# A change to a kernel

A Trainium2 kernel in raw Bass. Each change is traced through the code before it is run; then its result is given, and at the end why.

## The inputs

From the reference program:

~~~python
kernel_name = 'mk_gnn_resnorm_d4_gnn_r64_590b6a'
~~~

The reference program's inputs, by name, type and shape:

~~~text
x: float32 [50000, 256]
src: int32 [25000]
dst: int32 [25000]
edge_type_16: int32 [25000]
edge_type_24: int32 [25000]
edge_weight: float32 [25000]
L0_gnn_W: float32 [256, 512]
L0_gnn_gamma: float32 [256]
L0_gnn_beta: float32 [256]
L1_gnn_W1: float32 [16, 64, 4, 4]
L1_gnn_root1: float32 [256, 256]
L1_gnn_bias1: float32 [256]
L1_gnn_W2: float32 [16, 64, 4, 4]
L1_gnn_root2: float32 [256, 256]
L1_gnn_bias2: float32 [256]
L2_gnn_relation_emb: float32 [24, 256]
L2_gnn_fc_w: float32 [256, 512]
L2_gnn_fc_b: float32 [256]
L3_gnn_W1: float32 [256, 256]
L3_gnn_b1: float32 [256]
L3_gnn_W2: float32 [256, 256]
L3_gnn_b2: float32 [256]
~~~

## The kernel

This version passes the check below. Parts that the changes do not touch are left out, as marked.

~~~python
from contextlib import ExitStack
import numpy as np
import concourse.bass as bass
from concourse import mybir
F32 = mybir.dt.float32
BF16 = mybir.dt.bfloat16
F16 = mybir.dt.float16
I32 = mybir.dt.int32
ALU = mybir.AluOpType
ACT = mybir.ActivationFunctionType
AX = mybir.AxisListType
P = 128
# ... lines 13 to 16 left out
HOP, OCT = 16, 8
# ... lines 18 to 24 left out
ROW = D + 2 * R2
# ... lines 26 to 95 left out
def move_tiles(sp, graph, s, tiles, source, result, target, later=(), lead=0):
# ... lines 97 to 119 left out
    with sp.Fori(0, groups) as g:
        rows = rows_of("store", STORE, g * RING)
        next_rows = {n: rows_of(n, LOAD, (g + 1) * RING + n) for n in leads}
        for k in range(RING):
# ... lines 124 to 129 left out
            sp.dma_start(target[bass.ds(rows[k], P), :], result[:, k, :]).then_inc(s["stored"][k], 16)
# ... lines 131 to 197 left out
class Scatter:
    LISTS = 20
    def __init__(self, pool, sems, target, place, source):
        self.pool, self.sems, self.target, self.place, self.source, self.sent = pool, sems, target, place, source, 0
    def send(self, column):
        part = self.sent // self.LISTS
        if part >= 2 and self.sent % self.LISTS == 0:
            self.pool.wait_ge(self.sems[part % 2], part // 2 * self.LISTS * 16)
        self.pool.indirect_dma_start(self.target, bass.IndirectOffsetOnAxis(ap=self.place[:, column:column + 1], axis=0),
                                     self.source(column), None).then_inc(self.sems[part % 2], 16)
# ... lines 208 to 227 left out
        self.before = sb("before", [P, P], BF16)
        self.not_before = sb("not_before", [P, P], BF16)
def make_constants(nc, c):
    with Phase(nc, "const") as ph:
        made, numbered, spared = ph.sem("made"), ph.sem("numbered"), ph.sem("spared")
        with nc.Block() as block:
# ... lines 234 to 240 left out
            def _(pool):
# ... lines 242 to 253 left out
                for t in (c.ident, c.ident_b):
                    chain.step(pool.affine_select(out=t[:], in_=t[:], compare_op=ALU.not_equal, fill=1.0, base=0,
                                                  pattern=[[-1, P]], channel_multiplier=1))
                chain.step(pool.affine_select(out=c.before[:], in_=c.before[:], compare_op=ALU.is_ge, fill=1.0,
                                              base=0, pattern=[[-1, P]], channel_multiplier=1))
                chain.step(pool.affine_select(out=c.not_before[:], in_=c.not_before[:], compare_op=ALU.is_ge,
                                              fill=0.0, base=0, pattern=[[-1, P]], channel_multiplier=1))
# ... lines 261 to 563 left out
def run_pairs(eng, graph, steps):
    groups = load_groups(eng, graph)
    for n in range(-max(ahead for _, ahead in steps), 0):
        for step, ahead in steps:
            if n + ahead >= 0:
                step(Pair(0, n + ahead))
    with eng.Fori(0, groups) as g:
        for n in range(PAIRS):
            for step, ahead in steps:
                step(Pair(g, n + ahead))
def run_wide_pairs(eng, graph, steps):
    hops = load_hops(eng, graph)
    for n in range(-max(ahead for _, ahead in steps), 0):
        for step, ahead in steps:
            if n + ahead >= 0:
                step(WidePair(0, n + ahead))
    with eng.Fori(0, hops) as g:
        for n in range(RING):
            for step, ahead in steps:
                step(WidePair(g, n + ahead))
class Norm:
# ... lines 585 to 592 left out
    def centre(self, dve, pair):
        dve.tensor_scalar(self.minus_mean[:, pair.both], self.sum[:, pair.both], -1.0 / D, None, ALU.mult)\
            .then_inc(self.centred, 1)
    def square(self, act, pair, values):
        pair.wait(act, self.centred)
        for q, (j, k) in enumerate(pair.each()):
            if self.junk_slots == 4 and q >= 4:
                act.wait_ge(self.squared, j - 3)
            act.activation(self.junk[:, k % self.junk_slots, :], values[:, k, :], ACT.Square, bias=self.minus_mean[:, k:k + 1],
                           accum_out=self.squares[:, k:k + 1]).then_inc(self.squared, 1)
    def spread(self, act, pair, values):
        self.square(act, pair, values)
# ... lines 605 to 610 left out
    def shift(self, dve, pair):
# ... lines 612 to 614 left out
    def apply(self, act, s, pair, result, values, scale=None, done=None):
        pass_wait(act, s, self.shifted, pair.number + 1)
        for _, k in pair.each():
            act.wait_ge(s["stored"][k], (pair.lap + 1) * 16)
            act.activation(result[:, k, 0:D], values[:, k, :], ACT.Identity,
                           scale=(self.scale if scale is None else scale)[:, k:k + 1], bias=self.bias[:, k:k + 1])\
                .then_inc(s["out_ready"] if done is None else done, 1)
def mean_layer(nc, c, graph, w, gamma, beta, eps, x_in, x_both, x_out, relations, edges, records, rel_source, landing):
    with Phase(nc, "l0") as ph:
        gathered = landing.slots(RING)
        agg_t, products, scaled, shifted, summed, result = (
            ph.sb(k, [P, RING, D], F32) for k in ("agg_t", "products", "scaled", "shifted", "summed", "result"))
# ... lines 627 to 638 left out
        with nc.Block() as block:
            @block.sync
            def _(sp):
# ... lines 642 to 654 left out
                with sp.Fori(0, hops) as g:
                    for half in range(2):
# ... lines 657 to 659 left out
                        for k in range(RING):
# ... lines 661 to 663 left out
                            sp.dma_start(x_out[bass.ds(rows[k], P), :], result[:, k, :]).then_inc(s["stored"][k], 16)
# ... lines 665 to 686 left out
            def _(dve):
# ... lines 688 to 699 left out
                def centre_inner(pair):
                    pair.wait_items(dve, s["products"])
                    inner.centre(dve, pair)
# ... lines 703 to 716 left out
                def centre_outer(pair):
                    pair.wait_items(dve, s["summed"])
                    outer.centre(dve, pair)
# ... lines 720 to 725 left out
                run_wide_pairs(dve, graph, ((lambda p: inner.invert(dve, p), 1), (centre_inner, 2), (combine, 1),
                                       (lambda p: outer.invert(dve, p), 0), (lambda p: outer.shift(dve, p), 0),
                                       (accumulate, 5), (centre_outer, 1)))
            @block.scalar
            def _(act):
# ... lines 731 to 735 left out
                run_wide_pairs(act, graph, ((lambda p: outer.spread(act, p, summed), 0),
                                       (lambda p: inner.spread(act, p, products), 2), (take, 3),
                                       (lambda p: outer.apply(act, s, p, result, summed), 0)))
# ... lines 739 to 760 left out
def count_edges_and_message(nc, c, graphs, all_node_rows, relations, records, rel_source, name, blocks, x_in, messages, landing):
# ... lines 762 to 768 left out
    with Phase(nc, name) as ph:
# ... lines 770 to 792 left out
        with nc.Block() as block:
# ... lines 794 to 942 left out
            def _(pe):
# ... lines 944 to 974 left out
                def look_up(g, h):
# ... lines 976 to 994 left out
                for pair in range(PAIRS_ALL):
# ... lines 996 to 1000 left out
                    elif SCANNED <= pair < LOOKED:
                        look_up(pair - SCANNED, (pair - SCANNED) % 2)
# ... lines 1003 to 1009 left out
                with pe.Fori(COUNTED // 2, (groups + 1) // 2) as both:
                    for h in range(2):
                        look_up(both * 2 + h, h)
# ... lines 1013 to 1111 left out
def relation_layer(nc, c, graph, name, root, bias, eps, x_in, messages, x_out, landing, residual=None, project=None):
    with Phase(nc, name) as ph:
# ... lines 1114 to 1116 left out
        result = ph.sb("result", [P, RING, D if project is None else ROW], F32)
# ... lines 1118 to 1133 left out
        norm = Norm(ph, "norm", eps) if residual is not None else None
        both_bias = bias[:].unsqueeze(1).broadcast_to([P, 2, D])
        with nc.Block() as block:
            @block.sync
            def _(sp):
                later = () if residual is None else ((res, residual, s["in_res"], s["res_done"], 4 + 2 * r),)
                move_tiles(sp, graph, s, x, x_in, result, x_out, later, lead=4 + 2 * r)
# ... lines 1141 to 1144 left out
            def _(dve):
# ... lines 1146 to 1148 left out
                def add_up(pair, q):
# ... lines 1150 to 1166 left out
                def add_residual(pair):
                    pass_wait(dve, s, s["res_done"], pair.item + 2)
                    for j, k in pair.each():
                        dve.wait_ge(s["total"], j + 2)
                        dve.scalar_tensor_tensor(summed[:, k, :], total[:, k, :], 1.0, biased[:, k, :], ALU.mult, ALU.add,
                                                 accum_out=norm.sum[:, k:k + 1]).then_inc(s["summed"], 1)
                def centre(pair):
                    pair.wait_items(dve, s["summed"])
                    norm.centre(dve, pair)
                def finish(pair):
                    pair.wait(dve, s["projected"])
                    dve.tensor_copy(result[:, pair.both, D:], ps_p[pair.slot // 2 % 2]).then_inc(s["out_ready"], 2)
# ... lines 1179 to 1183 left out
                if residual is None:
                    steps = [(lambda p: add_up(p, 0), 1), (make_hot, 3), (lambda p: add_up(p, 1), 1), (add_bias, 0)]
                else:
                    steps = [(lambda p: add_up(p, 0), r + 1), (add_bias, r + 2), (lambda p: add_up(p, 1), r + 1), (make_hot, r + 3),
                             (lambda p: norm.invert(dve, p), r), (add_residual, r + 1), (lambda p: norm.shift(dve, p), r),
                             (centre, r + 1)] + ([(finish, 0)] if project is not None else [])
                run_pairs(dve, graph, steps)
            @block.scalar
            def _(act):
# ... lines 1193 to 1197 left out
                def relu(pair):
                    pass_wait(act, s, s["biased"], pair.number + 1)
                    for j, k in pair.each():
                        act.wait_ge(s["stored"][k], (pair.lap + 1) * 16)
                        act.activation(result[:, k, :], biased[:, k, :], ACT.Relu).then_inc(s["out_ready"], 1)
# ... lines 1203 to 1208 left out
                else:
# ... lines 1210 to 1212 left out
                    steps = [(lambda p: norm.spread(act, p, summed), r), (evacuate, r + 4)]
                    steps += [(evacuate_y, 1)] if project is not None else []
                    run_pairs(act, graph, steps + [(lambda p: norm.apply(act, s, p, result, summed, done=applied), r)])
            @block.tensor
            def _(pe):
# ... lines 1218 to 1237 left out
                def turn_y(pair):
                    pe.wait_ge(s["yt"], pair.number + 1)
                    pair.wait_items(pe, s["applied"])
                    for j, k in pair.each():
                        for f in range(2):
                            last = pe.transpose(ps_y[k // 2 % 2][:, k % 2, f * P:(f + 1) * P],
                                                result[:, k, f * P:(f + 1) * P], c.ident[:])
# ... lines 1245 to 1254 left out
def interaction_layer(nc, c, graph, w1, w2, bias, eps, x_in, x_out, landing):
    with Phase(nc, "l3") as ph:
        gathered = landing.slots(RING)
        x, agg_t, x_t, mix_t, biased, leaky, summed, result = (
            ph.sb(k, [P, RING, D], F32) for k in ("x", "agg_t", "x_t", "mix_t", "biased", "leaky", "summed",
                                                  "result"))
# ... lines 1261 to 1272 left out
        norm = Norm(ph, "norm", eps)
        with nc.Block() as block:
            @block.sync
            def _(sp):
                move_tiles(sp, graph, s, x, x_in, result, x_out, lead=2)
# ... lines 1278 to 1281 left out
            def _(dve):
# ... lines 1283 to 1308 left out
                def guard(pair):
# ... lines 1310 to 1315 left out
                def add(pair):
                    pair.wait(dve, s["inverted"])
                    for j, k in pair.each():
                        dve.scalar_tensor_tensor(summed[:, k, :], leaky[:, k, :], inverse[:, k:k + 1], x[:, k, :],
                                                 ALU.mult, ALU.add, accum_out=norm.sum[:, k:k + 1]).then_inc(s["summed"], 1)
                def centre(pair):
                    pair.wait_items(dve, s["summed"])
                    norm.centre(dve, pair)
# ... lines 1324 to 1327 left out
                run_pairs(dve, graph, ((guard, 1), (mix, 3), (invert, 1), (activate, 2), (add, 1),
                                       (lambda p: norm.invert(dve, p), 0), (lambda p: norm.shift(dve, p), 0),
                                       (accumulate, 5), (centre, 1)))
            @block.scalar
            def _(act):
# ... lines 1333 to 1336 left out
                def measure(pair):
                    for j, k in pair.each():
                        act.wait_ge(s["leaky"], j + 1)
                        act.activation(squares[:, k % 2, :], leaky[:, k, :], ACT.Square, accum_out=square_sum[:, k:k + 1])\
                            .then_inc(s["squared"], 1)
                    pair.wait_items(act, s["squared"])
                    act.activation(length[:, pair.both], square_sum[:, pair.both], ACT.Sqrt).then_inc(s["rooted"], 1)
                run_pairs(act, graph, ((lambda p: norm.spread(act, p, summed), 0), (measure, 2), (evacuate, 4),
                                       (lambda p: norm.apply(act, s, p, result, summed), 0)))
# ... lines 1346 to 1377 left out
class InverseRoot:
# ... lines 1379 to 1383 left out
    def guess(self, act, shift, pair):
        pair.wait(act, self.have_v)
        act.activation(self.log[:, pair.both], self.v[:, pair.both], ACT.Ln, scale=float(2 ** LN_SCALE)).then_inc(self.logged, 1)
        pair.wait(act, self.logged)
        act.activation(self.y[:, pair.both], self.log[:, pair.both], ACT.Exp, scale=-0.5, bias=shift[:])\
            .then_inc(self.first, 1)
    def square(self, dve, pair):
        pair.wait(dve, self.first)
        dve.tensor_tensor(self.a[:, pair.both], self.y[:, pair.both], self.y[:, pair.both], ALU.mult).then_inc(self.s_a, 1)
    def weigh(self, dve, pair):
        pair.wait(dve, self.s_a)
        dve.scalar_tensor_tensor(self.b[:, pair.both], self.a[:, pair.both], -0.5, self.v[:, pair.both], ALU.mult, ALU.mult)\
            .then_inc(self.s_b, 1)
    def improve(self, dve, pair):
        pair.wait(dve, self.s_b)
        dve.scalar_tensor_tensor(self.root[:, pair.both], self.b[:, pair.both], 1.5, self.y[:, pair.both], ALU.add, ALU.mult)\
            .then_inc(self.done, 1)
# ... lines 1401 to 1419 left out
def run_octets(eng, graph, steps):
    hops = load_hops(eng, graph)
    for n in range(-max(ahead for _, ahead in steps), 0):
        for step, ahead in steps:
            if n + ahead >= 0:
                step(Octet(0, n + ahead))
    with eng.Fori(0, hops) as g:
        for n in range(2):
            for step, ahead in steps:
                step(Octet(g, n + ahead))
def part(step, n):
    return lambda o: step(o, n)
OWN_FIRST, OWN_LAST = 0, OCT
def attention_hop(nc, c, graph, name, node_rows, w, x_in, x_out, landing, residual=None):
    last_hop = residual is not None
    width = D if last_hop else ROW
    own_pe = OWN_LAST if last_hop else OWN_FIRST
    own_dve = OCT - own_pe
    with Phase(nc, name) as ph:
# ... lines 1439 to 1448 left out
        result = ph.sb("result", [P, HOP, width], F32)
# ... lines 1450 to 1456 left out
        diag = ph.sb("diag", [P, OCT, P], F32) if own_pe else None
# ... lines 1458 to 1501 left out
        inv = InverseRoot(ph, "inv")
        if last_hop:
            norm, inv2 = Norm(ph, "norm", None, HOP), InverseRoot(ph, "inv2")
        with nc.Block() as block:
            @block.sync
            def _(sp):
# ... lines 1508 to 1522 left out
                def load_x(octet):
                    tiles = tiles_of("x", octet, x_in)
                    if octet.after(2):
                        if own_pe:
                            sp.wait_ge(s["agg_done"], octet.item - OCT)
                            sp.sem_inc(s["passed"], 1)
                        if own_dve:
                            sp.wait_ge(s["mixed"], (octet.number - 1) * own_dve)
# ... lines 1531 to 1544 left out
                def store(octet):
                    rows = rows_of("store", STORE, octet)
                    for q in range(OCT):
                        k = octet.base + q
                        sp.wait_ge(s["out_ready"], octet.item + (q + 2))
                        sp.dma_start(x_out[bass.ds(rows[q], P), :], result[:, k, :]).then_inc(s["stored"][k], 16)
# ... lines 1551 to 1587 left out
            def _(pool):
# ... lines 1589 to 1617 left out
                def diagonals(octet):
# ... lines 1619 to 1628 left out
                    pool.tensor_tensor(diag[:, 0:own_pe, :], c.ident[:].unsqueeze(1).broadcast_to([P, own_pe, P]),
                                       guarded[:, octet.half, 0:own_pe].unsqueeze(2).broadcast_to([P, own_pe, P]), ALU.mult)\
# ... lines 1631 to 1633 left out
                for n in range(2 * fixed + 3):
                    gather_fixed(Octet(0, n))
                    if own_pe and n > 0:
                        diagonals(Octet(0, n - 1))
                pool.sem_inc(s["index_copied"], 2 * (2 * fixed + 3))
                with pool.Fori(fixed, hops) as g:
                    for n in range(2):
                        gather(Octet(g, n + 3))
                        if own_pe:
# ... lines 1643 to 1647 left out
            def _(dve):
                dve_regs = [dve.alloc_register(f"{name}_dve_slot_{k}") for k in range(OCT)]
                def find_slots(o):
                    load_slots(dve, dve_regs, o)
                def find_nodes(o):
# ... lines 1653 to 1664 left out
                def scores(o):
# ... lines 1666 to 1677 left out
                def guard(o):
# ... lines 1679 to 1684 left out
                def add_self(o, h):
                    at = slots_of(dve, dve_regs)
                    first, end = halves[h]
                    if first <= own_pe:
                        pass_wait(dve, s, s["guarded"], o.number + 1)
                        pass_wait(dve, s, in_x[o.half], (o.lap + 1) * 16)
                    if h == 0:
                        wait_reuse(o)
                    for j, k in o.each()[max(first, own_pe):end]:
                        q = k % OCT
                        dve.wait_ge(s["agg_done"], o.item + bank_end(q))
                        dve.scalar_tensor_tensor(like_sums(q, z[:, k, :]),
                                                 like_sums(q, x[:, bass.ds(at[q] + o.base, 1), :].rearrange("p k d -> p (k d)")),
                                                 guarded[:, o.half, q:q + 1], sums(q), ALU.mult, ALU.add).then_inc(s["mixed"], 1)
                def add_up(o, h):
                    first, end = halves[h]
                    if h == 0:
                        pass_wait(dve, s, s["shrunk"], o.number + 1)
                        if own_pe:
                            wait_reuse(o)
                    if end > own_pe:
                        pass_wait(dve, s, s["mixed"], o.number * own_dve + end - own_pe)
                    for j, k in o.each()[first:end]:
                        q = k % OCT
                        if q < own_pe and (q == first or bank_end(q - 1) != bank_end(q)):
                            pass_wait(dve, s, s["agg_done"], o.item + bank_end(q))
                        dve.wait_ge(s["added"], j + 1)
                        if q < own_pe:
                            dve.scalar_tensor_tensor(like_sums(q, z[:, k, :]), like_sums(q, z[:, (k - 1) % HOP, :]),
                                                     shrink[:, o.half, q:q + 1], sums(q), ALU.mult, ALU.add).then_inc(s["added"], 1)
                        else:
                            dve.scalar_tensor_tensor(z[:, k, :], z[:, (k - 1) % HOP, :], shrink[:, o.half, q:q + 1], z[:, k, :],
                                                     ALU.mult, ALU.add).then_inc(s["added"], 1)
                def maximum(o):
                    o.wait(dve, s["e_done"])
                    dve.tensor_reduce(peak[:], ps_e[:], AX.X, ALU.max).then_inc(s["peak"], 1)
                    if o.after(1):
                        pass_wait(dve, s, s["wrapped"] if o.half == 0 else s["top"], o.lap if o.half == 0 else o.number)
                    o.wait(dve, s["peak"])
                    dve.tensor_tensor_scan(top[:, o.base + 1:o.base + 1 + OCT], restart[:, bass.ds(o.item, OCT)], peak[:],
                                           top[:, o.base:o.base + 1], ALU.add, ALU.max).then_inc(s["top"], 1)
                    o.wait(dve, s["top"])
                    dve.tensor_tensor(old_top[:], top[:, o.both], restart[:, bass.ds(o.item, OCT)], ALU.add)\
                        .then_inc(s["old_top"], 1)
                    dve.tensor_scalar(below[:, o.half, :], top[:, o.base + 1:o.base + 1 + OCT], -1.0, -FLOOR, ALU.mult, ALU.min)\
                        .then_inc(s["below"], 1)
                    dve.tensor_scalar(empty[:, o.half, :], top[:, o.base + 1:o.base + 1 + OCT], FLOOR, None, ALU.is_le)\
                        .then_inc(s["empty"], 1)
                    o.wait(dve, s["old_top"])
                    dve.tensor_tensor(minus[:, o.half, :], old_top[:], top[:, o.base + 1:o.base + 1 + OCT], ALU.subtract)\
                        .then_inc(s["minus"], 1)
                    if o.half == 1:
                        dve.tensor_copy(top[:, 0:1], top[:, HOP:HOP + 1]).then_inc(s["wrapped"], 1)
                def have_square(o):
                    o.wait_items(dve, s["squared"])
                    dve.tensor_scalar(inv.v[:, o.both], total_sq[:, o.both], TINY, None, ALU.max).then_inc(inv.have_v, 1)
                def add_residual(o):
                    at = slots_of(dve, dve_regs)
                    pass_wait(dve, s, inv.done, o.number + 1)
                    pass_wait(dve, s, in_res[o.half], (o.lap + 1) * 16)
                    for j, k in o.each():
                        dve.wait_ge(s["stored"][k], (o.lap + 1) * 16)
                        dve.scalar_tensor_tensor(result[:, k, :], z[:, k, :], inv.root[:, k:k + 1], res[:, bass.ds(at[k % OCT], 1), :],
                                                 ALU.mult, ALU.add, accum_out=norm.sum[:, k:k + 1]).then_inc(s["summed"], 1)
                def centre(o):
                    o.wait_items(dve, s["summed"])
                    norm.centre(dve, o)
                def have_variance(o):
                    o.wait_items(dve, norm.squared)
                    dve.tensor_scalar(inv2.v[:, o.both], norm.squares[:, o.both], 1.0 / D, EPS, ALU.mult, ALU.add)\
                        .then_inc(inv2.have_v, 1)
                def shift_bias(o):
                    o.wait(dve, inv2.done)
                    dve.tensor_tensor(norm.bias[:, o.both], norm.minus_mean[:, o.both], inv2.root[:, o.both],
                                      ALU.mult).then_inc(norm.shifted, 1)
                for buffer in (z[:, HOP - 1, :], top[:]):
                    dve.memset(buffer, 0.0)
                dve.drain().then_inc(s["zeroed"], 1)
                dve.tensor_scalar(restart[:], graph.keep[:], -2 * MASK, 2 * MASK, ALU.mult, ALU.add).then_inc(s["zeroed"], 1)
                dve.wait_ge(s["zeroed"], 2)
                dve.sem_inc(s["added"], 1)
# ... lines 1766 to 1779 stand in the diff
                def measure(o, first, n):
                    for j, k in o.each()[first:first + n]:
                        act.wait_ge(s["added"], j + 2)
                        act.activation(squares[:, k % OCT, :], z[:, k, 0:D], ACT.Square, accum_out=total_sq[:, k:k + 1])\
                            .then_inc(s["squared"], 1)
                def decay(o):
                    o.wait(act, s["minus"])
                    act.activation(shrink[:, o.half, :], minus[:, o.half, :], ACT.Exp).then_inc(s["shrunk"], 1)
                def chances(o, h):
                    if h == 0:
                        pass_wait(act, s, s["below"], o.number + 1)
                    if o.after(1):
                        act.wait_ge(s["p_turned"], o.number * 2 + (h - 1))
                    for j, k in o.each()[h * 4:h * 4 + 4]:
                        act.activation(chance[:, k % OCT, :], ps_e[:, k % OCT, :], ACT.Exp,
                                       bias=below[:, o.half, k % OCT:k % OCT + 1], accum_out=share[:, k:k + 1])\
                            .then_inc(s["chance"], 1)
                def take_chances(o, h):
                    act.wait_ge(s["p_turned"], o.number * 2 + (h + 1))
                    if o.after(1):
                        pass_wait(act, s, s["agg_done"], o.item + (h * 4 + 4 - OCT))
                    act.copy(hot[:, h * 4:h * 4 + 4, :], ps_e[:, h * 4:h * 4 + 4, :]).then_inc(s["made"], 1)
                def scale_rows(o, h):
                    pass_wait(act, s, inv.done, o.number + 1)
                    for j, k in o.each()[h * 4:h * 4 + 4]:
                        act.wait_ge(s["stored"][k], (o.lap + 1) * 16)
                        act.activation(result[:, k, :], z[:, k, :], ACT.Copy, scale=inv.root[:, k:k + 1])\
                            .then_inc(s["out_ready"], 1)
                def apply(o):
                    pass_wait(act, s, norm.shifted, o.number + 1)
                    for j, k in o.each():
                        act.activation(result[:, k, :], result[:, k, :], ACT.Identity, scale=inv2.root[:, k:k + 1],
                                       bias=norm.bias[:, k:k + 1]).then_inc(s["out_ready"], 1)
# ... lines 1813 to 1825 stand in the diff
                pe_regs = [pe.alloc_register(f"{name}_pe_slot_{k}") for k in range(OCT)]
                own_regs = [pe.alloc_register(f"{name}_pe_own_{k}") for k in range(OCT)]
                def find_slots(o):
                    load_slots(pe, pe_regs, o)
                def find_own(o):
                    load_slots(pe, own_regs, o)
                def wait_sums(o, q):
                    if o.after(1):
                        if q < own_pe:
                            pe.wait_ge(s["added"], o.item + (bank_end(q) + 1 - OCT))
                        else:
                            pe.wait_ge(s["mixed"], (o.number - 1) * own_dve + (bank_end(q) - own_pe))
                def own_rows(o, n):
                    at = slots_of(pe, own_regs)
                    if n == 0:
                        o.wait(pe, s["diag"])
                        pe.wait_ge(in_x[o.half], (o.lap + 1) * 16)
                        pe.sem_inc(s["passed"], 1)
                    for j, k in o.each()[2 * n:min(2 * n + 2, own_pe)]:
                        q = k % OCT
                        wait_sums(o, q)
                        for out, cols in parts_of(q):
                            pe.matmul(out, diag[:, q, :], x[:, bass.ds(at[q] + o.base, 1), cols].rearrange("p k d -> p (k d)"),
                                      start=opens(q), stop=False)
                def aggregate(o, n):
                    if n % 2 == 0:
                        pe.wait_ge(s["made"], o.number * 2 + (n // 2 + 1))
                        pe.wait_ge(in_g[o.half * 2 + n // 2], (o.lap + 1) * 64)
                        pe.sem_inc(s["passed"], 1)
                    for j, k in o.each()[2 * n:2 * n + 2]:
                        q = k % OCT
                        if q >= own_pe:
                            wait_sums(o, q)
                        for out, cols in parts_of(q):
                            last = pe.matmul(out, hot[:, q, :], gathered[:, k, cols], start=(q >= own_pe), stop=(q >= own_pe or closes(q)))
                        last.then_inc(s["agg_done"], 1)
                def spread(o):
                    o.wait(pe, s["score"])
                    o.wait(pe, s["masked"])
                    for h in range(2):
                        first = o.base + h * 4
                        if o.after(1):
                            pe.wait_ge(s["made"], o.number * 2 + (h - 1))
                        pe.matmul(ps_e[:, h * 4:h * 4 + 4, :], c.ident_b[:], mask[:, first:first + 4, :], start=True, stop=False)
                        for q in range(4):
                            last = pe.matmul(ps_e[:, h * 4 + q, :], score[:, first + q:first + q + 1].broadcast_to([P, P]),
                                             c.ident[:], start=False, stop=(q == 3))
                    last.then_inc(s["e_done"], 1)
                def turn_chances(o, h):
                    pe.wait_ge(s["chance"], o.item + h * 4 + 4)
                    for q in range(4):
                        last = pe.transpose(ps_e[:, h * 4 + q, :], chance[:, h * 4 + q, :], c.ident[:])
                    last.then_inc(s["p_turned"], 1)
                def look_up(o):
                    o.wait(pe, s["hot"])
                    pe.wait_ge(in_head[o.half], (o.lap + 1) * 16)
                    if o.after(1):
                        pe.wait_ge(s["both"], o.number)
                    if not last_hop and o.after(2):
                        pe.wait_ge(s["mixed"], (o.number - 1) * own_dve)
                    at = slots_of(pe, pe_regs)
                    pe.matmul(ps_s[:, 0:OCT * R2], c.ident[:], w.heads_bias[:].rearrange("p k r -> p (k r)"), start=True, stop=False)
                    for j, k in o.each():
                        last = pe.matmul(ps_a[:, k % OCT, :], hot_t[:, k, :],
                                         head[:, bass.ds(at[k % OCT] + o.base, 1), :].rearrange("p k r -> p (k r)"),
                                         start=False, stop=(k % OCT == OCT - 1))
                    last.then_inc(s["looked"], 1)
                def fill(o, n):
                    keep_busy(pe, c, ps_spare, n)
                def fill_early(o, n):
                    if o.after(1):
                        pe.wait_ge(s["mixed"], (o.number - 1) * own_dve + (7 - own_pe))
                    keep_busy(pe, c, ps_g[:, 4, 0:TILES + 1], n)
                def fill_late(o, n):
                    if own_pe:
                        pe.wait_ge(s["added"], o.item + 4)
                    else:
# ... lines 1903 to 1919 stand in the diff
        self.heads = sb("heads_w", [P, 2, 2 * R2], F32)
        self.heads_bias = sb("heads_bias", [P, OCT, R2], F32)
        self.l3 = [sb(f"l3_w{k}", [P, 2, D], F32) for k in range(2)]
        self.l3_bias = sb("l3_bias", [P, D], F32)
        self.eps = sb("eps", [P, 1], F32)
        self.shift = sb("shift", [P, 1], F32)
    def hold_first(self, sb):
        self.l0 = sb("l0_w", [P, 4, D], F32)
        self.gamma, self.beta = sb("gamma", [P, D], F32), sb("beta", [P, D], F32)
        self.root = [sb(f"root{k}", [P, 2, D], F32) for k in range(2)]
        self.bias = [sb(f"l1_bias{k}", [P, D], F32) for k in range(2)]
class WeightParts:
    def __init__(self, sb):
        self.fc = sb("fc", [P, 2, 2 * D + 1], F32)
        self.rel = sb("rel", [P, 2, R2], F32)
        self.bias2 = sb("bias2", [P, D], F32)
def load_weights(nc, sp, s_weights, w, parts, a):
    halves = "(b p) o -> p b o"
    loads = ((w.l0[:], a["L0_gnn_W"].rearrange(halves, p=P)),
             (w.root[0][:], a["L1_gnn_root1"].rearrange(halves, p=P)),
             (w.root[1][:], a["L1_gnn_root2"].rearrange(halves, p=P)),
             (w.l3[0][:], a["L3_gnn_W1"].rearrange(halves, p=P)),
             (w.l3[1][:], a["L3_gnn_W2"].rearrange(halves, p=P)),
             (parts.fc[:, :, 0:2 * D], a["L2_gnn_fc_w"].rearrange(halves, p=P)),
             (parts.rel[:], a["L2_gnn_relation_emb"].rearrange(halves, p=P)),
             (w.gamma[:], a["L0_gnn_gamma"].partition_broadcast(P)),
             (w.beta[:], a["L0_gnn_beta"].partition_broadcast(P)),
             (w.bias[0][:], a["L1_gnn_bias1"].partition_broadcast(P)),
             (w.bias[1][:], a["L1_gnn_bias2"].partition_broadcast(P)),
             (w.l3_bias[:], a["L3_gnn_b1"].partition_broadcast(P)),
             (parts.bias2[:], a["L3_gnn_b2"].partition_broadcast(P)))
    for dst, src in loads:
        sp.dma_start(dst, src).then_inc(s_weights, 16)
    with nc.allow_non_contiguous_dma(reason="256 values once"):
        sp.dma_start(parts.fc[:, :, 2 * D:], a["L2_gnn_fc_b"].rearrange("(b p o) -> p b o", p=P, o=1)).then_inc(s_weights, 16)
    return len(loads) + 1
def combine_weights(nc, c, w, parts, graph, records):
    with Phase(nc, "weights") as ph:
        ps_h = ph.ps("h", [P, 2 * D])
        ps_t = ph.ps("t", [P, 2 * D])
        s_in, s_v, s_fc = ph.sem("in"), ph.sem("v"), ph.sem("fc")
        fc, rel = parts.fc, parts.rel
        with nc.Block() as block:
            @block.sync
            def _(sp):
                sp.dma_start(graph.meta[:], records.rearrange("(p i) f -> p i f", p=P)).then_inc(s_in, 16)
                sp.wait_ge(s_in, 16)
            @block.vector
            def _(dve):
                chain = Chain(dve, s_v)
                dve.memset(w.eps[:], EPS)
                dve.memset(w.shift[:], float(np.log(2.0) * LN_SCALE / 2))
                chain.step(dve.tensor_tensor(w.l3_bias[:], w.l3_bias[:], parts.bias2[:], ALU.add))
                dve.wait_ge(s_fc, 1)
                chain.step(dve.tensor_copy(w.heads[:].rearrange("p f r -> p (f r)"), ps_h[:, 0:4 * R2]))
                chain.step(dve.tensor_copy(w.heads_bias[:], ps_t[:, 0:R2].unsqueeze(1).broadcast_to([P, OCT, R2])))
            @block.tensor
            def _(pe):
                for f in range(2):
                    for side in range(2):
                        out = ps_h[:, (f * 2 + side) * R2:(f * 2 + side + 1) * R2]
                        first = (1 - side) * D + f * P
                        for b in range(2):
                            pe.matmul(out, fc[:, b, first:first + P], rel[:, b, :], start=(b == 0), stop=(b == 1))
                for b in range(2):
                    last = pe.matmul(ps_t[:, 0:R2], fc[:, b, 2 * D:].broadcast_to([P, P]), rel[:, b, :], start=(b == 0), stop=(b == 1))
                last.then_inc(s_fc, 1)
def build(nc, a, out):
    def dram(name, shape, dt=F32):
        return nc.dram_tensor(name, shape, dt).ap()
    with ExitStack() as ctx:
        def sb(name, shape, dt):
            return ctx.enter_context(nc.sbuf_tensor(name, shape, dt))
        c, w = Constants(sb), Weights(sb)
        graphs = [Graph(sb, "by_src", False), Graph(sb, "by_dst", True)]
        by_src, by_dst = graphs
        item_records = [dram(f"item_records{o}", (P * ITEMS, FIELDS)) for o in range(2)]
        rel_source = dram("rel_source_rows", (MESSAGES, 1), I32)
        messages = dram("messages", (MESSAGES, D))
        item_rows = [(dram(f"rows_i{o}", (3, ITEMS), I32), dram(f"rows_f{o}", (ITEMS,))) for o in range(2)]
# ... lines 2000 to 2002 left out
        with ExitStack() as first:
            def sb_first(name, shape, dt):
                return first.enter_context(nc.sbuf_tensor(name, shape, dt))
# ... lines 2006 to 2056 left out
~~~

## The check

Each version is built for the chip and then run in the instruction-level simulator with its race detector on. The run must end, and the outputs must be finite and agree with the reference within bounds. A version can fail by a data race, a semaphore race, a deadlock, NaN or inf, wrong values, a read of memory that it has not written, or a refusal by the build. The simulator fills memory that was never written with NaN and refuses most reads of bytes that still belong to an earlier tile.

## Change 1, to the kernel above

~~~diff
--- before.py
+++ after.py
@@ -1766,14 +1766,13 @@
                 dve.sem_inc(s["out_ready"], 1)
                 square, weigh, improve = (lambda o: inv.square(dve, o)), (lambda o: inv.weigh(dve, o)), (lambda o: inv.improve(dve, o))
                 if last_hop:
-                    steps = [(add_residual, 0), (find_slots, 1), (centre, 0), (scores, 2), (part(add_up, 0), 1), (have_variance, 0), (maximum, 2)]
-                    steps += [(part(add_self, 1), 1)] if own_dve else []
-                    steps += [(part(add_up, 1), 1), (find_nodes, 3), (have_square, 1), (lambda o: inv2.square(dve, o), 0),
-                             (lambda o: inv2.weigh(dve, o), 0), (lambda o: inv2.improve(dve, o), 0), (square, 1),
-                             (weigh, 1), (shift_bias, 0), (improve, 1)]
+                    steps = [(add_residual, 0), (centre, 0), (scores, 2), (part(add_up, 0), 1), (maximum, 2), (find_slots, 1),
+                             (part(add_up, 1), 1), (find_nodes, 3), (have_variance, 0), (have_square, 1), (lambda o: inv2.square(dve, o), 0),
+                             (lambda o: inv2.weigh(dve, o), 0), (lambda o: inv2.improve(dve, o), 0), (shift_bias, 0), (square, 1),
+                             (weigh, 1), (improve, 1)]
                 else:
-                    steps = [(scores, 2), (square, 0), (weigh, 0), (improve, 0), (guard, 1), (part(add_self, 0), 1), (part(add_up, 0), 1),
-                             (maximum, 2), (part(add_self, 1), 1), (part(add_up, 1), 1), (find_nodes, 3), (find_slots, 2), (have_square, 1)]
+                    steps = [(part(add_self, 1), 1), (find_nodes, 3), (part(add_up, 0), 1), (part(add_up, 1), 1), (scores, 3), (find_slots, 2),
+                             (guard, 2), (part(add_self, 0), 2), (have_square, 1), (maximum, 3), (square, 1), (weigh, 1), (improve, 1)]
                 run_octets(dve, graph, steps)
             @block.scalar
             def _(act):
@@ -1813,13 +1812,13 @@
                 act.preload_act_table_set("natural_log_exp_and_others")
                 act.wait_ge(s["zeroed"], 2)
                 if last_hop:
-                    steps = [(lambda o: norm.square(act, o, result), 0), (lambda o: measure(o, 0, 4), 1), (lambda o: inv2.guess(act, w.shift, o), 0),
-                             (part(chances, 0), 2), (part(chances, 1), 2), (lambda o: measure(o, 4, 4), 1), (decay, 2),
-                             (lambda o: inv.guess(act, w.shift, o), 1), (part(take_chances, 0), 2), (part(take_chances, 1), 2), (apply, 0)]
+                    steps = [(lambda o: measure(o, 0, 4), 1), (part(chances, 0), 2), (part(chances, 1), 2), (lambda o: measure(o, 4, 4), 1),
+                             (lambda o: inv2.guess(act, w.shift, o), 0), (lambda o: inv.guess(act, w.shift, o), 1), (decay, 2),
+                             (part(take_chances, 0), 2), (apply, 0), (part(take_chances, 1), 2), (lambda o: norm.square(act, o, result), 1)]
                 else:
-                    steps = [(part(scale_rows, 0), 0), (part(scale_rows, 1), 0), (lambda o: measure(o, 0, 3), 1), (part(chances, 0), 2),
-                             (part(chances, 1), 2), (decay, 2), (part(take_chances, 0), 2), (lambda o: measure(o, 3, 5), 1),
-                             (part(take_chances, 1), 2), (lambda o: inv.guess(act, w.shift, o), 1)]
+                    steps = [(decay, 2), (part(scale_rows, 0), 0), (part(scale_rows, 1), 0), (part(take_chances, 1), 2),
+                             (lambda o: measure(o, 0, 3), 1), (lambda o: measure(o, 3, 5), 1), (lambda o: inv.guess(act, w.shift, o), 1),
+                             (part(chances, 0), 3), (part(chances, 1), 3), (part(take_chances, 0), 3)]
                 run_octets(act, graph, steps)
             @block.tensor
             def _(pe):
@@ -1903,17 +1902,14 @@
                         pe.wait_ge(s["mixed"], o.item + 3)
                     keep_busy(pe, c, ps_g[:, 0, 0:TILES + 1], n)
                 if last_hop:
-                    steps = [(find_slots, 3), (find_own, 1), (part(own_rows, 0), 1), (part(aggregate, 0), 1), (part(own_rows, 1), 1)]
-                    steps += [(part(own_rows, 2), 1), (part(aggregate, 1), 1), (part(aggregate, 2), 1), (part(own_rows, 3), 1)] if not own_dve else [
-                              (part(aggregate, 1), 1), (part(aggregate, 2), 1)]
-                    steps += [(spread, 2), (part(aggregate, 3), 1), (part(fill, 8), 2), (part(turn_chances, 0), 2),
-                             (part(turn_chances, 1), 2), (look_up, 3)]
+                    steps = [(find_slots, 3), (find_own, 1), (part(own_rows, 0), 1), (part(own_rows, 1), 1), (part(own_rows, 2), 1),
+                             (part(aggregate, 0), 1), (part(aggregate, 1), 1), (part(own_rows, 3), 1), (spread, 2), (part(aggregate, 2), 1),
+                             (part(aggregate, 3), 1), (part(fill, 4), 2), (part(turn_chances, 0), 2), (look_up, 3), (part(turn_chances, 1), 2)]
                 else:
-                    steps = [(find_slots, 3)]
-                    steps += [(find_own, 1), (part(own_rows, 0), 1), (part(own_rows, 1), 1)] if own_pe else []
-                    steps += [(part(aggregate, 0), 1), (part(aggregate, 1), 1), (part(fill_early, 4), 1), (spread, 2),
-                             (part(aggregate, 2), 1), (part(aggregate, 3), 1), (part(fill_late, 20), 1), (part(turn_chances, 0), 2),
-                             (part(fill_late, 4), 1), (part(turn_chances, 1), 2), (look_up, 3), (part(fill_late, 6), 1)]
+                    steps = [(find_slots, 2)]
+                    steps += [(part(aggregate, 0), 1), (part(aggregate, 1), 1), (look_up, 2), (part(aggregate, 2), 1), (spread, 2),
+                             (part(aggregate, 3), 1), (part(fill_late, 8), 1), (part(turn_chances, 0), 2), (part(fill_late, 4), 1),
+                             (part(turn_chances, 1), 2), (part(fill_late, 4), 1)]
                 run_octets(pe, graph, steps)
 class Weights:
     def __init__(self, sb):
~~~

### Trace

1. Hunks in the diff's order.
   - DVE, last hop: `find_slots` and `have_variance` move later, and `add_self` goes. Aheads stay, and this touches `added`, `norm.squared`, `inv2`.
   - DVE, other hops: `scores` and `maximum` go from 2 to 3, `guard` and `add_self` half 0 from 1 to 2, and `square`, `weigh`, `improve` from 0 to 1.
   - ACT, last hop: reordered, with `norm.square` from 0 to 1, placed last. It touches `result`, `norm.centred`, `norm.squared`.
   - ACT, other hops: both `chances` and `take_chances` 0 at 3, `take_chances` 1 at 2.
   - PE, last hop: `own_rows` moves ahead of `aggregate`, `fill` shrinks, `look_up` precedes `turn_chances` 1.
   - PE, other hops: `find_slots` and `look_up` go from 3 to 2, and the `own_pe` steps and `fill_early` go.

2. Removed conditional steps. With `last_hop`, `own_pe = OWN_LAST` = 8 and `own_dve` = 0, so the old DVE list had no `add_self` and the PE list took the `not own_dve` branch. Otherwise `own_pe = OWN_FIRST` = 0, so `own_rows` was absent there already. Nothing needed by the hop is lost. `fill_early` only ran `keep_busy`, and its `mixed` wait gated that filler, while `wait_sums` gates the real matmuls.

3. Other hops: can DVE scores at 3 meet PE look_up at 2? At DVE trip n, octet n+3 is scored after `find_nodes` of n+3. PE makes that look-up in trip n+1, after `aggregate` 0 and 1 of n+2. `aggregate` 0 waits `made >= 2(n+2)+1`, from ACT `take_chances` 0 of n+2, which ACT issues in trip n-1. `wait_sums` asks for `mixed` up to the bank end in octet n+1, and DVE supplies that by `add_self` 1 of n+1 at the start of trip n. For n=-3, DVE scores octet 0 and PE looks it up in its first trip, -2. No cycle appears here.

4. Other hops: DVE `maximum` of n+3 needs `spread` of n+3 in PE trip n+1. Spread waits `made >= 2(n+3)-1` and `2(n+3)`. Those are both `take_chances` of n+2: half 0 in ACT trip n-1, half 1 in ACT trip n before `chances` of n+3. Half 1 waits `p_turned >= 2(n+2)+2`, from PE trip n, and `agg_done >= 8(n+2)`, all of octet n+1, also PE trip n. `aggregate` 2 in PE trip n+1 waits on the same half 1. DVE `add_self` 0 of n+2 comes before `maximum` and waits on aggregates of PE trip n+1. The circle does not close.

5. Other hops, register use: `find_slots` loads n+2 in DVE trip n, `add_self` 0 uses it there, and `add_self` 1 uses the same octet first in trip n+1, before the next load. PE loads and uses octet n+2 in one trip. Does early `add_self` 0 overwrite live z? Octet n+2 shares slots with n, and DVE issues both `add_up` parts of n+1 first. The guard against ACT readers is `wait_reuse`, whose body is left out.

6. Last hop, DVE register order: `add_residual` of n uses what `find_slots` loaded in trip n-1, and the new load of n+1 still comes after it. PE `find_slots` and `look_up` both stay at 3, and `find_own` precedes the four `own_rows` parts. Those parts, moved early, still wait on `added` for the previous octet. For octet n+1 the limit is the octet-n sums, from DVE trip n-1. That closes.

7. Last hop, middle trip for `norm.square`. The method begins `pair.wait(act, self.centred)`. The only `centred` increment is in `Norm.centre`, `.then_inc(self.centred, 1)`, and DVE has `(centre, 0)`. At the end of ACT trip n, octet n+1 needs a count of n+2, which DVE gives in trip n+1 after `add_residual` of n+1. Can DVE reach it? In trip n it needs squares of n (ACT end of trip n-1), `inv2.guess` of n, `measure` and `inv.guess` of n+1, `chances` of n+2: all precede the ACT wait, except that `maximum` needs PE `spread`, fed by `take_chances` of n+1 from ACT trip n-1. `add_residual` of n+1 needs `inv.done` from DVE trip n and earlier stores. So a middle trip gets through.

8. First trips: ACT starts at n=-2. At n=-1, `norm.square` of octet 0 waits for count 1. DVE gives it in its trip 0 once `inv.root` of octet 0 is ready from its trip -1, which ACT's `measure` and `inv.guess` earlier in trip -1 feed. The start holds.

9. Last trip: what supplies the octet beyond the end? `run_octets` runs `with eng.Fori(0, hops) as g:` with `step(Octet(g, n + ahead))` and n in 0, 1, with no limit on `n + ahead`. With N = 2·hops octets, take hops = 4: N = 8.
   - DVE centres octets 0 to 7, so `centred` ends at 8.
   - ACT's final step is `norm.square` for octet 8, whose one-per-octet wait is number + 1 = 9.
   - DVE's list does run octet 8 in its ahead-1 steps (`add_up`, `have_square`, `improve`), which is why ACT's `measure` and `guess` at 1 are met. `add_residual` and `centre` at 0 never run for 8.
   
   After `run_octets(dve, graph, steps)` the DVE body ends and the scalar body begins, so no trailing increment is printed. The setup increments of `added` and `out_ready` do not feed `centred`. The body of the octet `wait` is left out, but the same form pairs `maximum`'s `o.wait(dve, s["peak"])` with one increment per octet issued just before it. That fits number + 1.

10. Is another fault met earlier? The changed non-last hop showed no circle or unordered pair in the printed lines. `apply` writes `result` of n after `shifted`, while the early square reads the other half, filled by DVE. ACT's squares of n precede `inv2.guess` of n through DVE's `have_variance` wait. No earlier data fault follows.

11. Weighing: the middle and first trips run, but ACT's last instruction group in the last hop waits for a ninth `centred` when only eight exist, on every schedule and for any hop count. The block cannot finish, so the forecast is a hang. The risk to this reading is the unprinted `wait` body and the unprinted semaphore setup.

Verdict before the run: it deadlocks (chance of passing: 4 in 100).

### Result

The version deadlocked.

~~~text
DeadlockException: Deadlock detected!
simulate(): machine quiescent with 8 timeline(s) still parked — deadlock:
  The program has branches, so an instruction said to be still to come may never run.
  Core 0: SP is stuck at I-21860 (EventSemaphore, just before kernel.py:1538): l2a_looked (Sem204) is 52 and must be >= 53. Everything found on this core that adds to it has run; PE I-24432 (Matmult, kernel.py:1888) is the last in program order.
  Core 0: DVE is stuck at I-23450 (TensorTensor, kernel.py:1669): l2a_looked (Sem204) is 52 and must be >= 53. Everything found on this core that adds to it has run; PE I-24432 (Matmult, kernel.py:1888) is the last in program order.
  Core 0: PL is stuck at I-24524 (EventSemaphore, just before kernel.py:84): barrier_Pool_Activation_PE_DVE_SP_gather (Sem96) is 1 and must be >= 4. PE I-24534 (Drain, just before kernel.py:95) would add 1, but comes 1 instruction after I-24518, where PE is stuck; 22 more instructions would add to it.
  Core 0: ACT is stuck at I-23811 (Activation, kernel.py:1386): l2a_inv_have_v (Sem113) is 50 and must be >= 51. DVE I-23298 (TensorScalarPtr, kernel.py:1740) adds 1 on each pass of its loop, and DVE is stuck in that loop at I-23450; 1 more instruction would add to it.
  Core 0: PE is stuck at I-24518 (EventSemaphore): barrier_Pool_Activation_PE_DVE_SP_release (Sem97) is 0 and must be >= 1. PL I-24525 
~~~

## Trying a fix

DVE, in `scores` likely, lacks `l2a_looked` 53; PE left its loop with 52. In the other-hops branch `(look_up, 2)` counts N+2, so N = 50; `(scores, 3)` asks N+3. SP also wants 53, so `look_up` must return to 3, behind `aggregate` 3 because its `mixed` wait needs that octet. The same slip: `maximum` at 3 outruns `spread` at 2; `add_self` 0 at 2 and `take_chances` 0 at 3 outrun `aggregate` at 1. Raising `aggregate` would spread the overrun, so the outrunning DVE and ACT steps move to the list's front, one ahead lower, keeping the cyclic order; `have_square` and `inv.guess` fall to 0 together. Step 9's `norm.square` fault, not yet reached, gets the same rotation. The message is cut at PL I-24525.

~~~diff
--- before.py
+++ after.py
@@ -1772,6 +1772,6 @@
                              (weigh, 1), (improve, 1)]
                 else:
-                    steps = [(part(add_self, 1), 1), (find_nodes, 3), (part(add_up, 0), 1), (part(add_up, 1), 1), (scores, 3), (find_slots, 2),
-                             (guard, 2), (part(add_self, 0), 2), (have_square, 1), (maximum, 3), (square, 1), (weigh, 1), (improve, 1)]
+                    steps = [(scores, 2), (find_slots, 1), (guard, 1), (part(add_self, 0), 1), (have_square, 0), (maximum, 2), (square, 0),
+                             (weigh, 0), (improve, 0), (part(add_self, 1), 1), (find_nodes, 3), (part(add_up, 0), 1), (part(add_up, 1), 1)]
                 run_octets(dve, graph, steps)
             @block.scalar
@@ -1813,11 +1813,12 @@
                 act.wait_ge(s["zeroed"], 2)
                 if last_hop:
-                    steps = [(lambda o: measure(o, 0, 4), 1), (part(chances, 0), 2), (part(chances, 1), 2), (lambda o: measure(o, 4, 4), 1),
-                             (lambda o: inv2.guess(act, w.shift, o), 0), (lambda o: inv.guess(act, w.shift, o), 1), (decay, 2),
-                             (part(take_chances, 0), 2), (apply, 0), (part(take_chances, 1), 2), (lambda o: norm.square(act, o, result), 1)]
+                    steps = [(lambda o: norm.square(act, o, result), 0), (lambda o: measure(o, 0, 4), 1), (part(chances, 0), 2),
+                             (part(chances, 1), 2), (lambda o: measure(o, 4, 4), 1), (lambda o: inv2.guess(act, w.shift, o), 0),
+                             (lambda o: inv.guess(act, w.shift, o), 1), (decay, 2), (part(take_chances, 0), 2), (apply, 0),
+                             (part(take_chances, 1), 2)]
                 else:
-                    steps = [(decay, 2), (part(scale_rows, 0), 0), (part(scale_rows, 1), 0), (part(take_chances, 1), 2),
-                             (lambda o: measure(o, 0, 3), 1), (lambda o: measure(o, 3, 5), 1), (lambda o: inv.guess(act, w.shift, o), 1),
-                             (part(chances, 0), 3), (part(chances, 1), 3), (part(take_chances, 0), 3)]
+                    steps = [(lambda o: inv.guess(act, w.shift, o), 0), (part(chances, 0), 2), (part(chances, 1), 2), (part(take_chances, 0), 2),
+                             (decay, 2), (part(scale_rows, 0), 0), (part(scale_rows, 1), 0), (part(take_chances, 1), 2),
+                             (lambda o: measure(o, 0, 3), 1), (lambda o: measure(o, 3, 5), 1)]
                 run_octets(act, graph, steps)
             @block.tensor
@@ -1907,8 +1908,8 @@
                              (part(aggregate, 3), 1), (part(fill, 4), 2), (part(turn_chances, 0), 2), (look_up, 3), (part(turn_chances, 1), 2)]
                 else:
-                    steps = [(find_slots, 2)]
-                    steps += [(part(aggregate, 0), 1), (part(aggregate, 1), 1), (look_up, 2), (part(aggregate, 2), 1), (spread, 2),
+                    steps = [(find_slots, 3)]
+                    steps += [(part(aggregate, 0), 1), (part(aggregate, 1), 1), (part(aggregate, 2), 1), (spread, 2),
                              (part(aggregate, 3), 1), (part(fill_late, 8), 1), (part(turn_chances, 0), 2), (part(fill_late, 4), 1),
-                             (part(turn_chances, 1), 2), (part(fill_late, 4), 1)]
+                             (part(turn_chances, 1), 2), (look_up, 3), (part(fill_late, 4), 1)]
                 run_octets(pe, graph, steps)
 class Weights:
~~~

`look_up` again ends at 53, and every printed wait on the last trip asks for no more than its supplier gives, `norm.square` included. On DVE and ACT the order around the loop stays the changed one, and the cut message shows that order reaching the last trip in the hop named l2a. The risks are `look_up` in its new neighbourhood, the unprinted `wait_reuse` and loads, and a race in the last hop, which has not run yet. A pass is more likely than not. Chance of passing: 77 in 100.

The patched version passed the check.

The pass confirms both tails end; it was not run on a chip. The patch raises the `looked` count to 53 and lowers what the outrunning DVE and ACT steps ask for, a cure, but gives up the mid-list `look_up` and the raised aheads. No run tested the `norm.square` hunk alone. "Raising `aggregate` would spread the overrun" is not what the printed counts show: at 2, its `mixed` and `made` waits ask for no more than `add_self` 1 at 1 and `take_chances` 1 at 2 give by the last trip. Left before `turn_chances` 0 in PE's list, it would close a circle instead, since `made` comes from `take_chances` 0, which waits for the `p_turned` of that same octet. The message's line 1669 falls between the printed `def scores(o):` and `def guard(o):`, so the DVE stop is in `scores`, although the wait itself is left out.

## Why change 1 failed

By `run_octets`, with N octets, a step at ahead a runs N+a times, so a wait for the step's own octet needs a supplier at the same ahead or more, unless increments outside the list make up the difference. Before the change, `look_up` at 3 stood over `scores` at 2, `spread` matched `maximum` at 2, and `aggregate` matched `add_self` at 1. A chip would hang too: the Trainium skill's debugging page names unsatisfiable semaphore waits as a cause.

The trace in hindsight. The forecast was right, but by a wrong cause for this stop. Step 9 counted the tail only for the last hop; the run stopped earlier, in `l2a`.

Step 3 is false at the tail: "PE makes that look-up in trip n+1". For n = 49 there is no trip 50. Step 4 fails alike: "`spread` of n+3 in PE trip n+1" has no such trip at the end, and neither do the "aggregates of PE trip n+1" that `add_self` 0 of n+2 awaits. Step 10's "No earlier data fault follows" concerned data and the run does not contradict it, but the hop it cleared hangs.

Step 9's `centred` shortfall, N against N+1, is likely real, but the failing run never reached it. The patched version has `norm.square` at 0 and lacks it. Steps 5 and 9 leaned on left-out bodies.

To carry over. When a change shifts the aheads in a software-pipelined step list, count each semaphore's increments and the highest wait at the final trip, in every variant of the kernel. A consumer whose ahead exceeds its producer's can run through every middle trip and hang at the end.
